# A change to a kernel

A Trainium2 kernel in raw Bass. Each change is traced through the code before it is run; then its result is given, and at the end why.

## The inputs

From the reference program:

~~~python
kernel_name = 'mk_conv_seq_d4_conv_nhwc512_r4_6b8c22'
~~~

The reference program's inputs, by name, type and shape:

~~~text
x: float32 [8, 16, 16, 128]
L0_conv_gn_gamma: float32 [128]
L0_conv_gn_beta: float32 [128]
L0_conv_wq: float32 [128, 128]
L0_conv_bq: float32 [128]
L0_conv_wk: float32 [128, 128]
L0_conv_bk: float32 [128]
L0_conv_wv: float32 [128, 128]
L0_conv_bv: float32 [128]
L1_conv_Wq: float32 [128, 16]
L1_conv_bq: float32 [16]
L1_conv_Wk: float32 [128, 16]
L1_conv_bk: float32 [16]
L1_conv_Wv: float32 [128, 128]
L1_conv_bv: float32 [128]
L1_conv_gamma: float32 [1]
L2_conv_Wb: float32 [128, 16]
L2_conv_Wc: float32 [128, 16]
L2_conv_Wd: float32 [128, 128]
L2_conv_gamma: float32 [1]
L3_conv_w_q: float32 [128, 128]
L3_conv_b_q: float32 [128]
L3_conv_w_k: float32 [128, 128]
L3_conv_b_k: float32 [128]
L3_conv_w_v: float32 [128, 128]
L3_conv_b_v: float32 [128]
L3_conv_w_o: float32 [128, 128]
L3_conv_b_o: float32 [128]
~~~

## The kernel

This version passes the check below. Parts that the changes do not touch are left out, as marked.

~~~python
import numpy as np
import concourse.bass as bass
from concourse import mybir
from contextlib import ExitStack
IMAGES, SIDE, C = 8, 16, 128
TOK = SIDE * SIDE
TILES = TOK // 128
GROUPS = 16
GN_EPS = 1e-3
DQK = C // 8
HEADS, DH = 8, 16
PSIDE = SIDE // 2
# ... lines 13 to 18 left out
PAIRS = HEADS // 2
BANKS = 8
BLK_ROWS = 128 // SIDE
HALF = IMAGES // 2
# ... lines 23 to 34 left out
    for part in range(PARTS):
# ... lines 36 to 38 left out
def arrange(i):
# ... lines 40 to 58 left out
    for part in range(PARTS):
        bkv3[STRIP * part:STRIP * part + HEADS] = pair(i["L3_conv_b_k"], i["L3_conv_b_v"]).reshape(HEADS, 128)
    return [
# ... lines 62 to 65 left out
         "gamma1": everywhere(i["L1_conv_gamma"]), "gamma2": everywhere(i["L2_conv_gamma"]), "bq3": bq3.T},
        {"w1qk": qk1, "w1v": i["L1_conv_Wv"], "w2qk_turned": turned2, "w2v": i["L2_conv_Wd"]},
        {"w3q": strips(i["L3_conv_w_q"]), "w3o": i["L3_conv_w_o"], "bo3": everywhere(i["L3_conv_b_o"]), "bkv3": bkv3,
         "w3kv": pair(i["L3_conv_w_k"], i["L3_conv_w_v"]).reshape(128, HEADS * 128)},
    ]
# ... lines 71 to 77 stand in the diff
        def sb(name, shape, dt=f32):
            return ctx.enter_context(nc.sbuf_tensor(name, shape, dt))
        def sem(name):
            return ctx.enter_context(nc.semaphore(name))
        CONST_F, CONST_B, W0, W12, W3 = range(5)
        packed = [sb(f"packed{n}", [128, ap.shape[1]], bf16 if n == CONST_B else f32) for n, (ap, _) in enumerate(packs)]
        part = {name: packed[n][:, a:b] for n, (_, where) in enumerate(packs) for name, (a, b) in where.items()}
        ident, group_avg, inv_count = part["ident"], part["group_avg"], part["inv_count"]
        mask_l, mask_r = part["mask_left"][0:BLK_ROWS + 1, :], part["mask_right"][0:BLK_ROWS + 1, :]
        chunk_of = part["chunk_of"][0:STRIP * PARTS, :]
# ... lines 88 to 94 stand in the diff
        prob = [sb(f"prob{g}", [128, TILES, 512]) for g in range(IMAGES)]
        probT = [sb(f"probT{g}", [128, TILES, 512]) for g in range(IMAGES)]
        negmax = [sb(f"negmax{g}", [128, TILES, HEADS]) for g in range(IMAGES)]
        total = [sb(f"total{g}", [128, TILES]) for g in range(IMAGES)]
        inv = [sb(f"inv{g}", [128, TILES, HEADS]) for g in range(IMAGES)]
        stats = sb("stats", [128, IMAGES, 2, 3])
        means = sb("means", [128, IMAGES])
# ... lines 102 to 107 stand in the diff
        q2v = [probT[g][:, 1, :] for g in range(IMAGES)]
# ... lines 109 to 139 stand in the diff
        def psum(kind, layer, g=0):
            return bank[place[kind, layer, g] % BANKS]
        def filled_by(kind, layer, g=0):
            return filled[place[kind, layer, g] % BANKS], 1
        def drained_by(kind, layer, g=0):
            return drained[place[kind, layer, g] % BANKS], 1
        def count(kind, layer, g=0):
            return place[kind, layer, g] // BANKS + 1
        def wait_filled(eng, kind, layer, g=0):
            eng.wait_ge(filled[place[kind, layer, g] % BANKS], count(kind, layer, g))
        def wait_drained(eng, kind, layer, g=0):
            eng.wait_ge(drained[place[kind, layer, g] % BANKS], count(kind, layer, g))
        def view(ap, n):
            return ap.rearrange("p (n f) -> p n f", n=n)
        s_packed = [sem(f"packed_loaded{n}") for n in range(len(packs))]
        s_x = [sem(f"x_loaded{g}") for g in range(IMAGES)]
        s_y = sem("y_stored")
        s_half, s_zero, s_ones, s_bkv = sem("half_set"), sem("zeros_set"), sem("ones_set"), sem("kv_bias_step")
        s_gated, s_bias = sem("gates_applied"), sem("biases_scaled")
        s_norm, s_moments, s_rstd, s_factors, s_normed = (sem(n) for n in (
            "norm_step", "channel_moments", "inverse_deviations", "norm_factors", "x_normed"))
        s_qk1 = sem("qk1_ready")
# ... lines 162 to 188 stand in the diff
                wait_drained(sp, "y", 3, g)
                sp.dma_start(out_v[g], y[g][:, :, :]).then_inc(s_y, 16)
            sp.wait_ge(s_y, 16 * IMAGES)
        @block.gpsimd
# ... lines 193 to 241 stand in the diff
                act.wait_ge(s_factors, g // HALF + 1)
                last = nc.scalar.activation(xT[g][:, :], view(psum("xT", 0, g - g % 2)[:, :], 2)[:, g % 2, :], ACT.Identity,
                                            bias=shift_gn[:, g:g + 1], scale=scale_gn[:, g:g + 1])
                last.then_inc(*(drained_by("xT", 0, g - 1) if g % 2 else (s_normed, 1)))
            def values(layer, g):
                kind = "v" if layer == 0 else "qkv"
                wait_filled(act, kind, layer, g)
# ... lines 249 to 251 left out
                elif layer == 1:
                    act.wait_ge(s_qk1, g + 1)
                    last = nc.scalar.activation(v[g][:, :, :], view(ps[:, TOK:], TILES), ACT.Copy)
                else:
                    last = nc.scalar.activation(q2v[g], ps[:, :], ACT.Copy)
# ... lines 257 to 263 stand in the diff
                last.then_inc(*drained_by("scores", layer, g))
            def kv_strips(g):
                for k in range(2):
                    wait_filled(act, f"kv{k}", 3, g)
                    for b in range(DVE_STRIPS, STRIPS):
                        if b == STRIPS - 1:
                            act.wait_ge(s_strips, g + k + 1)
                        last = nc.scalar.activation(*kv_strip(g, k, b), ACT.Copy)
                    last.then_inc(*drained_by(f"kv{k}", 3, g))
            def queries3(g):
                wait_filled(act, "q", 3, g)
                for a in range(HALVES):
                    last = nc.scalar.activation(qT[g][:, a, :], psum("q", 3, g)[:, TOK * a:TOK * a + TOK], ACT.Identity,
                                                bias=part["bq3"][:, a:a + 1], scale=float(DH) ** -0.5)
                last.then_inc(*drained_by("q", 3, g))
            def values3(g):
                wait_filled(act, "vd", 3, g)
                ps = psum("vd", 3, g)[:, 0:2 * PAIRS * STRIP].rearrange("p (i e) -> p i e", e=STRIP)
                vd = vdiag[g // 2][:, :, :, :].rearrange("p (i two) c e -> p i two c e", two=2)
                for c2 in range(2):
                    for odd in range(2):
# ... lines 285 to 329 stand in the diff
            def link(ins):
                ins.then_inc(s_norm, 1)
                steps[0] += 1
                dve.wait_ge(s_norm, steps[0])
# ... lines 334 to 340 stand in the diff
                link(nc.vector.tensor_tensor(spread[:, at, :], stats[:, at, :, 1],
                                             means[:, at].unsqueeze(2).broadcast_to([128, HALF, 2]), ALU.subtract))
# ... lines 343 to 348 stand in the diff
            def factors(g):
                at = slice(g, g + HALF)
                dve.wait_ge(s_packed[W0], 16)
                dve.wait_ge(s_rstd, g // HALF + 1)
                link(nc.vector.tensor_scalar(scale_gn[:, at], var_gn[:, at], part["gn_gamma"], None, ALU.mult))
                link(nc.vector.tensor_tensor(means[:, at], means[:, at], scale_gn[:, at], ALU.mult))
                nc.vector.tensor_scalar(shift_gn[:, at], means[:, at], -1.0, part["gn_beta"], ALU.mult, ALU.add).then_inc(s_factors, 1)
            def prepare():
                nc.vector.tensor_scalar(part["bv1"], part["bv1"], part["gamma1"], None, ALU.mult).then_inc(s_bias, 1)
                nc.vector.tensor_scalar(part["bq3"], part["bq3"], float(DH) ** -0.5, None, ALU.mult).then_inc(s_bias, 1)
                dve.wait_ge(s_packed[W3], 16)
                nc.vector.tensor_copy(bkv3_parts[:, :], bkv3).then_inc(s_bkv, 1)
                done = 1
                for k in range(1, PARTS):
                    for at in (slice(STRIP * p, STRIP * p + STRIP) for p in range(k, PARTS)):
                        dve.wait_ge(s_bkv, done)
                        nc.vector.tensor_tensor(bkv3[at], bkv3[at], bkv3_parts[at, :], ALU.subtract).then_inc(s_bkv, 1)
                        dve.wait_ge(s_bkv, done + 1)
# ... lines 367 to 377 stand in the diff
                    ps = psum("qk", 0, g)
                    nc.vector.tensor_scalar(qT[g][:, 0, :], ps[:, 0:TOK], part["bq0"], float(C) ** -0.5, ALU.add, ALU.mult)
                    nc.vector.tensor_scalar(qT[g][:, 1, :], ps[:, TOK:], part["bk0"], None, ALU.add).then_inc(*drained_by("qk", 0, g))
                if layer == 1:
                    wait_filled(dve, "qkv", 1, g)
                    ps = psum("qkv", 1, g)
                    nc.vector.tensor_scalar(qT[g][0:DQK, 0, :], ps[0:DQK, 0:TOK], part["bq1"][0:DQK], 0.0, ALU.add, ALU.max)
                    nc.vector.tensor_scalar(qT[g][0:DQK, 1, :], ps[STRIP:STRIP + DQK, 0:TOK], part["bk1"][0:DQK], 0.0,
                                            ALU.add, ALU.max).then_inc(s_qk1, 1)
            def maxima(layer, g):
                wait_filled(dve, "scores", layer, g)
                nc.vector.tensor_reduce(out=negmax[g][:, :, 0], in_=view(psum("scores", layer, g)[:, 0:TILES * keys_of(layer)], TILES),
                                        op=ALU.max, axis=AX.X, negate=True).then_inc(s_max, 1)
# ... lines 391 to 397 stand in the diff
                wait_filled(dve, "o", layer, g)
                ps = psum("o", layer, g)[:, 0:TOK]
                if layer < 2:
                    last = nc.vector.scalar_tensor_tensor(out=xT[g][:, :], in0=ps, scalar=part[("bv0", "bv1")[layer]],
                                                          in1=xT[g][:, :], op0=ALU.add, op1=ALU.add)
                else:
                    last = nc.vector.tensor_tensor(xT[g][:, :], ps, xT[g][:, :], ALU.add)
                last.then_inc(*drained_by("o", layer, g))
            def scores3(g, t):
                wait_filled(dve, f"scores{t}", 3, g)
                s3 = view(psum(f"scores{t}", 3, g)[:, :], HEADS)
                nc.vector.tensor_reduce(out=negmax[g][:, t, :], in_=s3, op=ALU.max, axis=AX.X, negate=True).then_inc(s_max3, 1)
                dve.wait_ge(s_max3, TILES * g + t + 1)
                nc.vector.tensor_tensor(view(prob[g][:, t, :], HEADS), s3,
                                        negmax[g][:, t, :].unsqueeze(2).broadcast_to([128, HEADS, KEYS]), ALU.add)\
                    .then_inc(*drained_by(f"scores{t}", 3, g))
            def outputs3(g):
                wait_filled(dve, "pv", 3, g)
                pv = psum("pv", 3, g)[:, 0:TILES * HEADS * (DH + 1)].rearrange("p (c e) -> p c e", e=DH + 1)
                inv3 = inv[g][:, :, :].rearrange("p t c -> p (t c)")
                nc.vector.reciprocal(inv3, pv[:, :, DH]).then_inc(s_inv3, 1)
                dve.wait_ge(s_inv3, g + 1)
# ... lines 420 to 475 stand in the diff
            def begin(kind, layer, g=0):
                b, n = place[kind, layer, g] % BANKS, count(kind, layer, g)
                if n > 1:
                    pe.wait_ge(drained[b], n - 1)
                return bank[b]
            def averages(kind, g, of):
# ... lines 482 to 484 left out
                last.then_inc(*filled_by(kind, 0, g))
            def project(layer, g):
                if layer == 0 and g % 2 == 0:
                    pe.wait_ge(s_normed, g // 2 + 1)
                elif layer == 0:
                    wait_drained(pe, "xT", 0, g - 1)
                else:
                    wait_drained(pe, "o", layer - 1, g)
                kind = ("qk", "qkv", "qkv")[layer]
                ps = begin(kind, layer, g)
                if layer == 0:
                    mm(ps[:, 0:TOK], part["w0q"], xT[g][:, :], start=True, stop=True)
                    mm(ps[:, TOK:], part["w0k"], xT[g][:, :], start=True, stop=True).then_inc(*filled_by(kind, layer, g))
# ... lines 498 to 503 left out
                last.then_inc(*filled_by(kind, layer, g))
            def values0(g):
                ps = begin("v", 0, g)
                for t in range(TILES):
                    last = mm(ps[:, C * t:C * t + C], xT[g][:, 128 * t:128 * t + 128], part["w0v"], start=True, stop=True)
                last.then_inc(*filled_by("v", 0, g))
            def score(layer, g):
                if layer == 1:
                    pe.wait_ge(s_qk1, g + 1)
                else:
                    wait_drained(pe, ("qk", "qkv", "qkv")[layer], layer, g)
# ... lines 515 to 517 left out
                for t in range(TILES):
                    at = slice(128 * t, 128 * t + 128)
                    if layer == 1:
                        mm(ps[:, at], q[:, at], k[:, at], start=True, stop=False)
                        last = mm(ps[:, at], mask_l, mask_r, start=False, stop=True)
                    else:
                        last = mm(ps[:, TOK * t:TOK * t + TOK], q[:, at], k, start=True, stop=True)
                last.then_inc(*filled_by("scores", layer, g))
# ... lines 526 to 532 stand in the diff
            def apply(layer, g):
                wait_drained(pe, ("v", "qkv", "qkv")[layer], layer, g)
                wait_drained(pe, "probT", layer, g)
                vals = q2v[g][:, TOK:].rearrange("p (t c) -> p t c", c=C) if layer == 2 else v[g][:, :, :]
# ... lines 537 to 543 left out
                last.then_inc(*filled_by("o", layer, g))
            def keys_values3(g):
                pe.wait_ge(s_pool, (g + 2) * POOL_STEPS)
                half = HEADS // 2
                for k in range(2):
                    ps = begin(f"kv{k}", 3, g)
                    mm(ps[:, :], bkv3_parts[:, :], chunk_of[:, 512 * k:512 * k + 512], start=True, stop=False, skip_group_check=True)
                    for c in range(half * k, half * k + half):
                        at = 128 * (c % half)
# ... lines 553 to 555 left out
                    last.then_inc(*filled_by(f"kv{k}", 3, g))
            def queries3(g):
                ps = begin("q", 3, g)
                for a in range(HALVES):
                    last = mm(ps[:, TOK * a:TOK * a + TOK], part["w3q"][:, 128 * a:128 * a + 128], xT[g][:, :], start=True, stop=True)
                last.then_inc(*filled_by("q", 3, g))
            def turn_values3(g):
                wait_drained(pe, "kv0", 3, g)
                wait_drained(pe, "kv1", 3, g)
                ps = begin("vd", 3, g)
                for i in range(2 * PAIRS):
                    last = transpose(ps[:, STRIP * i:STRIP * i + STRIP], kdiag[g // 2][0:STRIP, 0, 128 * i:128 * i + 128],
                                     ident[0:STRIP, 0:STRIP])
                last.then_inc(*filled_by("vd", 3, g))
            def score3(g, t):
# ... lines 571 to 578 left out
                last.then_inc(*filled_by(f"scores{t}", 3, g))
            def turn_prob3(g, t):
                pe.wait_ge(s_exp3, TILES * g + t + 1)
                ps = begin(f"probT{t}", 3, g)
                for p in range(PAIRS):
                    last = transpose(ps[:, 128 * p:128 * p + 128], prob[g][:, t, 128 * p:128 * p + 128], ident)
                last.then_inc(*filled_by(f"probT{t}", 3, g))
            def apply3(g):
                wait_drained(pe, "vd", 3, g - g % 2)
                ps = begin("pv", 3, g)
                for t in range(TILES):
                    wait_drained(pe, f"probT{t}", 3, g)
                    for p in range(PAIRS):
                        for s in range(STRIPS):
                            at = (t * PAIRS + p) * 2 * (DH + 1)
# ... lines 594 to 597 left out
                last.then_inc(*filled_by("pv", 3, g))
            def turn_output3(g):
                wait_drained(pe, "pv", 3, g)
                ps = begin("oT", 3, g)
                for t in range(TILES):
                    last = transpose(ps[:, 128 * t:128 * t + 128], o_tok[g][:, t, :], ident)
                last.then_inc(*filled_by("oT", 3, g))
            def out3(g):
                wait_drained(pe, "oT", 3, g)
                ps = begin("y", 3, g)
                for t in range(TILES):
# ... lines 609 to 676 stand in the diff
    import concourse.bacc as _bacc
    from concourse import mybir as _mybir
    from concourse.bass_utils import run_bass_kernel_spmd as _run
    nc = _bacc.Bacc("TRN2", target_bir_lowering=False, num_devices=1)
# ... lines 681 to 683 left out
    packs = []
    for n, group in enumerate(groups):
        where, at = {}, 0
# ... lines 687 to 693 left out
        packs.append((nc.dram_tensor(f"in_pack{n}_dram", a.shape, _mybir.dt.from_np(a.dtype), kind="ExternalInput").ap(), where))
# ... lines 695 to 699 left out
~~~

## The check

Each version is built for the chip and then run in the instruction-level simulator with its race detector on. The run must end, and the outputs must be finite and agree with the reference within bounds. A version can fail by a data race, a semaphore race, a deadlock, NaN or inf, wrong values, a read of memory that it has not written, or a refusal by the build. The simulator fills memory that was never written with NaN and refuses most reads of bytes that still belong to an earlier tile. The race detector takes semaphore waits and drains, with what follows from them, as order. Queue order serves between TensorE's matmuls and transposes, except in the row-tile case below; on another engine it does not order a compute instruction's write after an earlier compute instruction's read, whatever the distance. It also counts as data races, when nothing orders them, two engines on one PSUM bank and 32-partition quadrant, reads included; two matmuls from different row tiles of one tiling mode into one bank and quadrant; and two Pool instructions in which different Q7 cores both read or both write the same 16 partitions, the cores being counted from each operand's start partition. A wait on an engine's compute instruction covers its earlier compute instructions. Most reads of SBUF or PSUM bytes last written under another tensor's name are refused, padding included.

## Change 1, to the kernel above

~~~diff
--- before.py
+++ after.py
@@ -71,7 +71,7 @@
 def build(nc, x, packs, out):
     f32, bf16 = mybir.dt.float32, mybir.dt.bfloat16
     ALU, ACT, AX = mybir.AluOpType, mybir.ActivationFunctionType, mybir.AxisListType
-    x_v = x.rearrange("b (t a) w c -> b (a w) t c", t=TILES)
+    x_v = x.rearrange("b (t a) w c -> (a w) b t c", t=TILES)
     out_v = out.rearrange("b (t a) w c -> b (a w) t c", t=TILES)
     ctx = ExitStack()
     with ctx:
@@ -88,7 +88,8 @@
         bkv3 = part["bkv3"][0:STRIP * PARTS, :]
         bkv3_parts = sb("bkv3_parts", [STRIP * PARTS, 128], bf16)
         w2g = sb("w2g", [128, C])
-        x_in = [sb(f"x_in{g}", [128, TILES, C]) for g in range(IMAGES)]
+        x_all = sb("x_all", [128, IMAGES, TILES, C])
+        x_in = [x_all[:, g] for g in range(IMAGES)]
         xT = [sb(f"xT{g}", [128, TOK]) for g in range(IMAGES)]
         qT = [sb(f"qT{g}", [128, 2, TOK]) for g in range(IMAGES)]
         v = [sb(f"v{g}", [128, TILES, C]) for g in range(IMAGES)]
@@ -102,6 +103,7 @@
         spread = sb("spread", [128, IMAGES, 2])
         scale_gn, shift_gn = sb("scale_gn", [128, IMAGES]), sb("shift_gn", [128, IMAGES])
         var_gn, neg_half = sb("var_gn", [128, IMAGES]), sb("neg_half", [128, HALF])
+        warm = sb("warm", [128, 1])
         poolT = [sb(f"poolT{i}", [128, 2, PSIDE, PSIDE]) for i in range(IMAGES // 2)]
         kdiag = [sb(f"kdiag{i}", [128, STRIPS, 2 * HEADS * KEYS]) for i in range(IMAGES // 2)]
         vdiag = [sb(f"vdiag{i}", [128, 2 * HEADS, 2, DH + 1]) for i in range(IMAGES // 2)]
@@ -109,31 +111,29 @@
         poolW = [prob[g][:, 0, 0:SIDE * PSIDE].rearrange("p (h w) -> p h w", w=PSIDE) for g in range(IMAGES)]
         o_tok, oT, y = v, [qT[g][:, 0, :] for g in range(IMAGES)], x_in
         bank = [ctx.enter_context(nc.psum_tensor(f"bank{b}", [128, 512], f32)) for b in range(BANKS)]
-        A, B = range(0, HALF), range(HALF, IMAGES)
-        stages = [("project", 0, A), ("project", 0, B)]
-        for layer in range(3):
-            following = [("project", layer + 1)] if layer < 2 else [("kvq", 3)]
-            stages += [("score", layer, A)] if layer == 0 else []
-            stages += [("score", layer, B)] if layer == 0 else []
-            stages += [("apply", layer, A), (*following[0], A), ("apply", layer, B)]
-            stages += [("score", layer + 1, A), ("project", layer + 1, B), ("score", layer + 1, B)] if layer < 2 else []
-        stages += [("score3", 3, A), ("kvq", 3, B), ("apply3", 3, A), ("score3", 3, B), ("out3", 3, A), ("apply3", 3, B),
-                   ("out3", 3, B)]
-        order = [("xT", 0, g) for g in range(0, IMAGES, 2)]
-        order += [(kind, 0, g) for g in (0, HALF) for kind in ("group mean", "group var")]
-        order += [("w2g", 2, 0)]
-        for stage, layer, images in stages:
-            kinds = {"project": (("qk",), ("v",)) if layer == 0 else (("qkv",),), "score": (("scores",),),
-                     "apply": (("probT",), ("o",)), "score3": (("scores0", "scores1"),),
-                     "apply3": (("probT0", "probT1"), ("pv",)), "out3": (("oT",), ("y",))}
-            if stage == "kvq":
-                for g in images[::2]:
-                    order += [("kv0", 3, g), ("kv1", 3, g), ("q", 3, g), ("q", 3, g + 1)]
-                continue
-            if stage == "score3":
-                order += [("vd", 3, g) for g in images[::2]]
-            for together in kinds[stage]:
-                order += [(kind, layer, g) for g in images for kind in together]
+        steps = [("norm", 0, 0), ("qk", 0, 4), ("v", 0, 4), ("scores", 0, 4), ("scale", 0, 3), ("probT", 0, 3), ("o", 0, 3)]
+        for layer in (1, 2):
+            steps += [("qkv", layer, 3), ("scores", layer, 3), ("scale", layer, 2), ("probT", layer, 3), ("o", layer, 2)]
+        steps += [("pool", 3, 0), ("kv", 3, 3), ("q", 3, 1), ("vd", 3, 2), ("scores3", 3, 1), ("probT3", 3, 4), ("pv", 3, 3),
+                  ("oT", 3, 3), ("y", 3, 2)]
+        due, start = [], 0
+        for n, (kind, layer, distance) in enumerate(steps):
+            start += distance
+            for g in range(IMAGES):
+                if kind not in ("kv", "vd"):
+                    due.append((start + g, -n, kind, layer, g))
+                elif g % 2:
+                    due.append((start + g, -n, kind, layer, g - 1))
+        sequence = [task[2:] for task in sorted(due)]
+        sequence.insert(sequence.index(("qkv", 1, 0)), ("setup", 1, 0))
+        sequence.insert(sequence.index(("scores", 2, 0)), ("setup", 2, 0))
+        order = [("xT", 0, 0), ("xT", 0, 2)]
+        order += [("group mean", 0, 0), ("xT", 0, 4), ("group var", 0, 0), ("xT", 0, 6)]
+        order += [("group mean", 0, HALF), ("group var", 0, HALF), ("w2g", 2, 0)]
+        parts_of = {"kv": ("kv0", "kv1"), "scores3": ("scores0", "scores1"), "probT3": ("probT0", "probT1"),
+                    "norm": (), "scale": (), "pool": (), "setup": ()}
+        for step, layer, g in sequence:
+            order += [(kind, layer, g) for kind in parts_of.get(step, (step,))]
         place = {tile: n for n, tile in enumerate(order)}
         filled = [sem(f"filled{b}") for b in range(BANKS)]
         drained = [sem(f"drained{b}") for b in range(BANKS)]
@@ -162,27 +162,26 @@
         s_max, s_inv, s_scaled0, s_scaled1 = (sem(n) for n in ("max_ready", "inv_ready", "prob0_scaled", "prob1_scaled"))
         s_pool = sem("pool_step")
         s_strips, s_max3, s_exp3, s_inv3 = sem("kdiag_strips"), sem("max3_ready"), sem("exp3_ready"), sem("inv3_ready")
-        def unit(layer, g):
-            return layer * IMAGES + g + 1
+        def nth(step, layer, g):
+            return [(s, l, n) for s, l, n in sequence if s == step].index((step, layer, g)) + 1
         def keys_of(layer):
             return 128 if layer == 1 else TOK
         def kv_strip(g, k, b):
             at, half = slice(STRIP * b, STRIP * b + STRIP), HEADS // 2
             to = kdiag[g // 2][at, b, :].rearrange("p (j c m) -> p c j m", c=HEADS, m=HKEY)[:, half * k:half * k + half, :, :]
             return to, psum(f"kv{k}", 3, g)[at, :].rearrange("p (c j m) -> p c j m", c=half, m=HKEY)
-        LAG = 2
         POOL_STEPS = 5
         KV_BIAS_STEPS = 1 + PARTS * (PARTS - 1)
         DVE_STRIPS = 2
-        EARLY = 2
+        EARLY, LATE = 2, 2
         block = ctx.enter_context(nc.Block())
         def clear_kdiag(eng, g):
             at = slice(g % 2 * HEADS * KEYS, (g % 2 + 1) * HEADS * KEYS)
             eng.memset(kdiag[g // 2][:, :, at], 0.0).then_inc(s_zero, 1)
         @block.sync
         def _(sp):
-            for g in range(0, IMAGES, 2):
-                sp.dma_start(x_in[g][:, :, :], x_v[g]).then_inc(s_x[g], 16)
+            for g in range(0, IMAGES, 4):
+                sp.dma_start(x_all[:, g:g + 2], x_v[:, g:g + 2]).then_inc(s_x[g], 16)
             sp.dma_start(packed[W12][:, :], packs[W12][0]).then_inc(s_packed[W12], 16)
             sp.dma_start(packed[CONST_B][:, :], packs[CONST_B][0]).then_inc(s_packed[CONST_B], 16)
             for g in range(IMAGES):
@@ -193,49 +192,48 @@
         def _(pool):
             nc.gpsimd.memset(neg_half[:, :], -0.5).then_inc(s_half, 1)
             pool.wait_ge(s_half, 1)
-            for g in range(EARLY):
+            for g in range(EARLY, IMAGES - LATE):
                 clear_kdiag(nc.gpsimd, g)
             for n in range(2):
                 wait_drained(pool, "group var", 0, n * HALF)
                 at = slice(n * HALF, (n + 1) * HALF)
                 nc.gpsimd.tensor_tensor(var_gn[:, at], var_gn[:, at], neg_half[:, :], ALU.pow).then_inc(s_rstd, 1)
-            for g in range(2 * EARLY, IMAGES):
-                clear_kdiag(nc.gpsimd, g)
             pool.wait_ge(s_packed[W12], 16)
             pool.wait_ge(s_packed[W0], 16)
             for w, gate in (("w1v", "gamma1"), ("w2v", "gamma2")):
                 nc.gpsimd.tensor_scalar(part[w], part[w], part[gate], None, ALU.mult).then_inc(s_gated, 1)
-            for i in range(IMAGES // 2):
-                nc.gpsimd.memset(vdiag[i][:, :, :, :], 0.0).then_inc(s_zero, 1)
-            for stage, layer, images in stages:
-                for g in images:
-                    if stage == "score":
-                        pool.wait_ge(s_inv, unit(layer, g))
-                        p = prob[g][:, 1, 0:keys_of(layer)]
-                        nc.gpsimd.tensor_tensor(p, p, inv[g][:, 1, 0:1].broadcast_to([128, keys_of(layer)]), ALU.mult)\
-                            .then_inc(s_scaled1, 1)
-                    if stage == "kvq":
-                        wait_drained(pool, "o", 2, g)
-                        xi = xT[g][:, :].rearrange("p (h w) -> p h w", w=SIDE)
-                        w, p = poolW[g], poolT[g // 2][:, g % 2, :, :]
-                        first = g * POOL_STEPS
-                        nc.gpsimd.tensor_tensor(w[:, :, :], xi[:, :, 0::2], xi[:, :, 1::2], ALU.add).then_inc(s_pool, 1)
-                        pool.wait_ge(s_pool, first + 1)
-                        nc.gpsimd.tensor_tensor(w[:, :, 0:PSIDE - 1], w[:, :, 0:PSIDE - 1], xi[:, :, 2::2], ALU.add)\
-                            .then_inc(s_pool, 1)
-                        pool.wait_ge(s_pool, first + 2)
-                        nc.gpsimd.tensor_tensor(p, w[:, 0::2, :], w[:, 1::2, :], ALU.add).then_inc(s_pool, 1)
-                        pool.wait_ge(s_pool, first + 3)
-                        nc.gpsimd.tensor_tensor(p[:, 0:PSIDE - 1, :], p[:, 0:PSIDE - 1, :], w[:, 2::2, :], ALU.add).then_inc(s_pool, 1)
-                        pool.wait_ge(s_pool, first + 4)
-                        nc.gpsimd.tensor_tensor(p, p, view(inv_count, PSIDE), ALU.mult).then_inc(s_pool, 1)
+            for step, layer, g in sequence:
+                if step == "scale":
+                    pool.wait_ge(s_inv, nth("scale", layer, g))
+                    p = prob[g][:, 1, 0:keys_of(layer)]
+                    nc.gpsimd.tensor_tensor(p, p, inv[g][:, 1, 0:1].broadcast_to([128, keys_of(layer)]), ALU.mult)\
+                        .then_inc(s_scaled1, 1)
+                if step == "setup" and layer == 1:
+                    for late in range(IMAGES - LATE, IMAGES):
+                        clear_kdiag(nc.gpsimd, late)
+                    for i in range(IMAGES // 2):
+                        nc.gpsimd.memset(vdiag[i][:, :, :, :], 0.0).then_inc(s_zero, 1)
+                if step == "pool":
+                    wait_drained(pool, "o", 2, g)
+                    xi = xT[g][:, :].rearrange("p (h w) -> p h w", w=SIDE)
+                    w, p = poolW[g], poolT[g // 2][:, g % 2, :, :]
+                    first = g * POOL_STEPS
+                    nc.gpsimd.tensor_tensor(w[:, :, :], xi[:, :, 0::2], xi[:, :, 1::2], ALU.add).then_inc(s_pool, 1)
+                    pool.wait_ge(s_pool, first + 1)
+                    nc.gpsimd.tensor_tensor(w[:, :, 0:PSIDE - 1], w[:, :, 0:PSIDE - 1], xi[:, :, 2::2], ALU.add)\
+                        .then_inc(s_pool, 1)
+                    pool.wait_ge(s_pool, first + 2)
+                    nc.gpsimd.tensor_tensor(p, w[:, 0::2, :], w[:, 1::2, :], ALU.add).then_inc(s_pool, 1)
+                    pool.wait_ge(s_pool, first + 3)
+                    nc.gpsimd.tensor_tensor(p[:, 0:PSIDE - 1, :], p[:, 0:PSIDE - 1, :], w[:, 2::2, :], ALU.add).then_inc(s_pool, 1)
+                    pool.wait_ge(s_pool, first + 4)
+                    nc.gpsimd.tensor_tensor(p, p, view(inv_count, PSIDE), ALU.mult).then_inc(s_pool, 1)
         @block.scalar
         def _(act):
             act.dma_start(packed[CONST_F][:, :], packs[CONST_F][0]).then_inc(s_packed[CONST_F], 16)
-            for g in range(1, IMAGES, 2):
-                act.dma_start(x_in[g][:, :, :], x_v[g]).then_inc(s_x[g], 16)
-                if g == 3:
-                    act.dma_start(packed[W0][:, :], packs[W0][0]).then_inc(s_packed[W0], 16)
+            for g in range(2, IMAGES, 4):
+                act.dma_start(x_all[:, g:g + 2], x_v[:, g:g + 2]).then_inc(s_x[g], 16)
+            act.dma_start(packed[W0][:, :], packs[W0][0]).then_inc(s_packed[W0], 16)
             act.dma_start(packed[W3][:, :], packs[W3][0]).then_inc(s_packed[W3], 16)
             def normalise(g):
                 wait_filled(act, "xT", 0, g - g % 2)
@@ -257,7 +255,7 @@
                 last.then_inc(*drained_by(kind, layer, g))
             def exponentials(layer, g):
                 keys = keys_of(layer)
-                act.wait_ge(s_max, unit(layer, g))
+                act.wait_ge(s_max, nth("scores", layer, g))
                 for t in range(TILES):
                     last = nc.scalar.activation(prob[g][:, t, 0:keys], psum("scores", layer, g)[:, keys * t:keys * t + keys],
                                                 ACT.Exp, bias=negmax[g][:, t, 0:1], accum_out=total[g][:, t:t + 1])
@@ -285,45 +283,42 @@
                         last = nc.scalar.activation(vd[KEYS * c2:KEYS * c2 + KEYS, :, odd, c2, 0:DH],
                                                     ps[KEYS * odd:KEYS * odd + KEYS, :, DH:], ACT.Copy)
                 last.then_inc(*drained_by("vd", 3, g))
-            for g in range(IMAGES):
-                normalise(g)
-            for stage, layer, images in stages:
-                if stage == "project":
-                    for g in images:
-                        values(layer, g)
-                if stage == "score":
-                    for g in images:
-                        exponentials(layer, g)
-                if stage == "apply":
-                    keys = keys_of(layer)
-                    for g in images:
-                        wait_filled(act, "probT", layer, g)
-                        nc.scalar.activation(probT[g][:, 0, 0:TILES * keys], psum("probT", layer, g)[:, 0:TILES * keys], ACT.Copy)\
-                            .then_inc(*drained_by("probT", layer, g))
-                if stage == "kvq":
-                    act.wait_ge(s_zero, IMAGES + IMAGES // 2)
-                    act.wait_ge(s_bias, 2)
-                    for g in images[::2]:
-                        kv_strips(g)
-                        queries3(g)
-                        queries3(g + 1)
-                if stage == "score3":
-                    for g in images[::2]:
-                        values3(g)
-                    for g in images:
-                        for t in range(TILES):
-                            wait_drained(act, f"scores{t}", 3, g)
-                            nc.scalar.activation(prob[g][:, t, :], prob[g][:, t, :], ACT.Exp).then_inc(s_exp3, 1)
-                if stage == "apply3":
-                    for g in images:
-                        for t in range(TILES):
-                            wait_filled(act, f"probT{t}", 3, g)
-                            nc.scalar.activation(probT[g][:, t, :], psum(f"probT{t}", 3, g)[:, :], ACT.Copy)\
-                                .then_inc(*drained_by(f"probT{t}", 3, g))
-                if stage == "out3":
-                    for g in images:
-                        wait_filled(act, "oT", 3, g)
-                        nc.scalar.activation(oT[g], psum("oT", 3, g)[:, 0:TOK], ACT.Copy).then_inc(*drained_by("oT", 3, g))
+            act.wait_ge(s_packed[CONST_F], 16)
+            nc.scalar.activation(warm[:, :], ident[:, 0:1], ACT.Exp)
+            for step, layer, g in sequence:
+                if step == "norm":
+                    normalise(g)
+                if step in ("v", "qkv"):
+                    values(layer, g)
+                if step == "scores":
+                    exponentials(layer, g)
+                if step == "probT":
+                    wait_filled(act, "probT", layer, g)
+                    keys = TILES * keys_of(layer)
+                    nc.scalar.activation(probT[g][:, 0, 0:keys], psum("probT", layer, g)[:, 0:keys], ACT.Copy)\
+                        .then_inc(*drained_by("probT", layer, g))
+                if step == "kv":
+                    if g == 0:
+                        act.wait_ge(s_zero, IMAGES + IMAGES // 2)
+                    kv_strips(g)
+                if step == "q":
+                    if g == 0:
+                        act.wait_ge(s_bias, 2)
+                    queries3(g)
+                if step == "vd":
+                    values3(g)
+                if step == "scores3":
+                    for t in range(TILES):
+                        wait_drained(act, f"scores{t}", 3, g)
+                        nc.scalar.activation(prob[g][:, t, :], prob[g][:, t, :], ACT.Exp).then_inc(s_exp3, 1)
+                if step == "probT3":
+                    for t in range(TILES):
+                        wait_filled(act, f"probT{t}", 3, g)
+                        nc.scalar.activation(probT[g][:, t, :], psum(f"probT{t}", 3, g)[:, :], ACT.Copy)\
+                            .then_inc(*drained_by(f"probT{t}", 3, g))
+                if step == "oT":
+                    wait_filled(act, "oT", 3, g)
+                    nc.scalar.activation(oT[g], psum("oT", 3, g)[:, 0:TOK], ACT.Copy).then_inc(*drained_by("oT", 3, g))
         @block.vector
         def _(dve):
             steps = [0]
@@ -334,7 +329,7 @@
             def moments(g):
                 wait_filled(dve, "xT", 0, g - g % 2)
                 nc.vector.bn_stats(stats[:, g, :, :], view(psum("xT", 0, g - g % 2)[:, :], 2)[:, g % 2, :]).then_inc(s_moments, 1)
-            def variances(g):
+            def deviations(g):
                 at = slice(g, g + HALF)
                 wait_filled(dve, "group mean", 0, g)
                 link(nc.vector.tensor_scalar(means[:, at], psum("group mean", 0, g)[:, 0:HALF], 0.5, None, ALU.mult))
@@ -343,6 +338,8 @@
                 link(nc.vector.tensor_tensor(spread[:, at, :], spread[:, at, :], spread[:, at, :], ALU.mult))
                 nc.vector.scalar_tensor_tensor(out=spread[:, at, :], in0=stats[:, at, :, 2], scalar=2.0 / TOK, in1=spread[:, at, :],
                                                op0=ALU.mult, op1=ALU.add).then_inc(*drained_by("group mean", 0, g))
+            def variances(g):
+                at = slice(g, g + HALF)
                 wait_filled(dve, "group var", 0, g)
                 nc.vector.tensor_scalar(var_gn[:, at], psum("group var", 0, g)[:, 0:HALF], 0.5, GN_EPS, ALU.mult, ALU.add)\
                     .then_inc(*drained_by("group var", 0, g))
@@ -367,11 +364,12 @@
                         nc.vector.tensor_copy(bkv3_parts[at, :], bkv3[at]).then_inc(s_bkv, 1)
                         done += 2
                 assert done == KV_BIAS_STEPS
+                dve.wait_ge(s_bias, 2)
+            def ones():
+                dve.wait_ge(s_zero, IMAGES + IMAGES // 2)
                 for i in range(IMAGES // 2):
-                    dve.wait_ge(s_zero, IMAGES + i + 1)
                     for c2 in range(2):
                         nc.vector.memset(vdiag[i][KEYS * c2:KEYS * c2 + KEYS, :, c2, DH:DH + 1], 1.0).then_inc(s_ones, 1)
-                dve.wait_ge(s_bias, 2)
             def queries_keys(layer, g):
                 if layer == 0:
                     wait_filled(dve, "qk", 0, g)
@@ -391,7 +389,7 @@
             def scale_prob(layer, g):
                 wait_drained(dve, "scores", layer, g)
                 nc.vector.reciprocal(inv[g][:, :, 0], total[g][:, :]).then_inc(s_inv, 1)
-                dve.wait_ge(s_inv, unit(layer, g))
+                dve.wait_ge(s_inv, nth("scale", layer, g))
                 p = prob[g][:, 0, 0:keys_of(layer)]
                 nc.vector.tensor_scalar(p, p, inv[g][:, 0, 0:1], None, ALU.mult).then_inc(s_scaled0, 1)
             def update(layer, g):
@@ -420,56 +418,49 @@
                 nc.vector.tensor_tensor(o_tok[g][:, :, :].rearrange("p t (c d) -> p (t c) d", d=DH), pv[:, :, 0:DH],
                                         inv3.unsqueeze(2).broadcast_to([128, TILES * HEADS, DH]), ALU.mult)\
                     .then_inc(*drained_by("pv", 3, g))
-            for g in range(EARLY, 2 * EARLY):
+            for g in range(EARLY):
                 clear_kdiag(nc.vector, g)
-            for g in A:
+            for g in range(HALF):
                 moments(g)
+            deviations(0)
+            moments(HALF)
+            moments(HALF + 1)
             variances(0)
-            for g in B:
-                moments(g)
+            moments(HALF + 2)
+            moments(HALF + 3)
             factors(0)
+            deviations(HALF)
             variances(HALF)
             factors(HALF)
             wait_filled(dve, "w2g", 2)
             nc.vector.tensor_copy(w2g[:, :], psum("w2g", 2)[:, 0:C]).then_inc(*drained_by("w2g", 2))
-            for stage, layer, images in stages:
-                if stage == "project":
-                    for g in images:
-                        queries_keys(layer, g)
-                    if layer == 0 and images is B:
-                        prepare()
-                if stage == "score":
-                    for g in images:
-                        maxima(layer, g)
-                        if g - LAG in images:
-                            scale_prob(layer, g - LAG)
-                    for g in images[HALF - LAG:]:
-                        scale_prob(layer, g)
-                if stage == "apply":
-                    for g in images:
-                        update(layer, g)
-                if stage == "kvq":
-                    if images is A:
-                        dve.wait_ge(s_zero, IMAGES + IMAGES // 2)
-                    for g in images[::2]:
-                        for k in range(2):
-                            wait_filled(dve, f"kv{k}", 3, g)
-                            for b in range(DVE_STRIPS):
-                                last = nc.vector.tensor_copy(*kv_strip(g, k, b))
-                            last.then_inc(s_strips, 1)
-                if stage == "score3":
-                    for g in images:
-                        for t in range(TILES):
-                            scores3(g, t)
-                if stage == "apply3":
-                    for g in images:
-                        outputs3(g)
-                if stage == "out3":
-                    for g in images:
-                        wait_filled(dve, "y", 3, g)
-                        nc.vector.tensor_tensor(y[g][:, :, :], view(psum("y", 3, g)[:, 0:TOK], TILES),
-                                                part["bo3"].unsqueeze(1).broadcast_to([128, TILES, C]), ALU.add)\
-                            .then_inc(*drained_by("y", 3, g))
+            for step, layer, g in sequence:
+                if step in ("qk", "qkv"):
+                    queries_keys(layer, g)
+                if step == "setup":
+                    (prepare, ones)[layer - 1]()
+                if step == "scores":
+                    maxima(layer, g)
+                if step == "scale":
+                    scale_prob(layer, g)
+                if step == "o":
+                    update(layer, g)
+                if step == "kv":
+                    for k in range(2):
+                        wait_filled(dve, f"kv{k}", 3, g)
+                        for b in range(DVE_STRIPS):
+                            last = nc.vector.tensor_copy(*kv_strip(g, k, b))
+                        last.then_inc(s_strips, 1)
+                if step == "scores3":
+                    for t in range(TILES):
+                        scores3(g, t)
+                if step == "pv":
+                    outputs3(g)
+                if step == "y":
+                    wait_filled(dve, "y", 3, g)
+                    nc.vector.tensor_tensor(y[g][:, :, :], view(psum("y", 3, g)[:, 0:TOK], TILES),
+                                            part["bo3"].unsqueeze(1).broadcast_to([128, TILES, C]), ALU.add)\
+                        .then_inc(*drained_by("y", 3, g))
         @block.tensor
         def _(pe):
             mm, transpose = nc.tensor.matmul, nc.tensor.transpose
@@ -526,7 +517,7 @@
             def turn_prob(layer, g):
                 ps = begin("probT", layer, g)
                 for t, scaled in enumerate((s_scaled0, s_scaled1)):
-                    pe.wait_ge(scaled, unit(layer, g))
+                    pe.wait_ge(scaled, nth("scale", layer, g))
                     for k in range(keys_of(layer) // 128):
                         last = transpose(ps[:, TOK * k + 128 * t:TOK * k + 128 * t + 128], prob[g][:, t, 128 * k:128 * k + 128], ident)
                 last.then_inc(*filled_by("probT", layer, g))
@@ -609,68 +600,70 @@
                     mm(ps[:, C * t:C * t + C], oT[g][:, 128 * t:128 * t + 128], part["w3o"], start=True, stop=False)
                     last = mm(ps[:, C * t:C * t + C], xT[g][:, 128 * t:128 * t + 128], ident, start=False, stop=True)
                 last.then_inc(*filled_by("y", 3, g))
-            pe.wait_ge(s_packed[CONST_F], 16)
-            for g in range(IMAGES):
+            def turn_images(g):
                 pe.wait_ge(s_x[g], 16)
-                ps = begin("xT", 0, g - g % 2)
-                for t in range(TILES):
-                    last = transpose(view(ps[:, :], 2)[:, g % 2, 128 * t:128 * t + 128], x_in[g][:, t, :], ident)
-                if g % 2:
-                    last.then_inc(*filled_by("xT", 0, g - 1))
-            for g in (0, HALF):
+                ps = begin("xT", 0, g)
+                for n in range(2 * TILES):
+                    last = transpose(ps[:, 128 * n:128 * n + 128], x_in[g + n // TILES][:, n % TILES, :], ident)
+                last.then_inc(*filled_by("xT", 0, g))
+            def group_means(g):
                 pe.wait_ge(s_moments, g + HALF)
                 averages("group mean", g, stats[:, g:g + HALF, :, 1])
+            def group_variances(g):
                 wait_drained(pe, "group mean", 0, g)
                 averages("group var", g, spread[:, g:g + HALF, :])
+            pe.wait_ge(s_packed[CONST_F], 16)
+            turn_images(0)
+            turn_images(2)
+            group_means(0)
+            turn_images(4)
+            group_variances(0)
+            turn_images(6)
+            group_means(HALF)
+            group_variances(HALF)
             pe.wait_ge(s_packed[W12], 16)
             turned = part["w2qk_turned"][0:DQK, :]
             mm(begin("w2g", 2)[:, 0:C], turned[:, 0:C], turned[:, C:], start=True, stop=True).then_inc(*filled_by("w2g", 2))
             pe.wait_ge(s_packed[W0], 16)
-            for stage, layer, images in stages:
-                if stage == "project":
-                    if layer == 1:
+            for step, layer, g in sequence:
+                if step in ("qk", "qkv"):
+                    if step == "qkv" and g == 0:
                         pe.wait_ge(s_gated, 2)
-                    if layer == 2:
                         wait_drained(pe, "w2g", 2)
-                    for g in images:
-                        project(layer, g)
-                    for g in images if layer == 0 else ():
-                        values0(g)
-                if stage == "score":
-                    if layer == 1:
+                    project(layer, g)
+                if step == "v":
+                    values0(g)
+                if step == "scores":
+                    if layer == 1 and g == 0:
                         pe.wait_ge(s_packed[CONST_B], 16)
-                    for g in images:
-                        score(layer, g)
-                if stage == "apply":
-                    for g in images:
-                        turn_prob(layer, g)
-                    for g in images:
-                        apply(layer, g)
-                if stage == "kvq":
-                    pe.wait_ge(s_packed[W3], 16)
-                    pe.wait_ge(s_bkv, KV_BIAS_STEPS)
-                    for g in images[::2]:
-                        keys_values3(g)
-                        queries3(g)
-                        queries3(g + 1)
-                if stage == "score3":
-                    for g in images[::2]:
-                        turn_values3(g)
-                    for g in images:
-                        for t in range(TILES):
-                            score3(g, t)
-                if stage == "apply3":
-                    pe.wait_ge(s_ones, IMAGES)
-                    for g in images:
-                        for t in range(TILES):
-                            turn_prob3(g, t)
-                    for g in images:
-                        apply3(g)
-                if stage == "out3":
-                    for g in images:
-                        turn_output3(g)
-                    for g in images:
-                        out3(g)
+                    score(layer, g)
+                if step == "probT":
+                    turn_prob(layer, g)
+                if step == "o":
+                    apply(layer, g)
+                if step == "kv":
+                    if g == 0:
+                        pe.wait_ge(s_packed[W3], 16)
+                        pe.wait_ge(s_bkv, KV_BIAS_STEPS)
+                    keys_values3(g)
+                if step == "q":
+                    queries3(g)
+                if step == "vd":
+                    turn_values3(g)
+                if step == "scores3":
+                    for t in range(TILES):
+                        score3(g, t)
+                if step == "probT3":
+                    for t in range(TILES):
+                        turn_prob3(g, t)
+                if step == "pv":
+                    if g == 0:
+                        pe.wait_ge(s_ones, IMAGES)
+                    apply3(g)
+                if step == "oT":
+                    turn_output3(g)
+                if step == "y":
+                    out3(g)
 def kernel(**inputs):
     import numpy as _np
     import ml_dtypes as _mld
~~~

### Trace

1. Hunks, in the diff's order.
   - `x_v` is regrouped to `(a w) b t c`.
   - `x_in` becomes slices of one `x_all`; `warm` [128, 1] is added.
   - `stages` is replaced by a skewed `sequence`, which redefines `order`, `place` and every bank.
   - `unit` becomes `nth`, indexing `s_max`, `s_inv`, `s_scaled0` and `s_scaled1`.
   - The SP and ACT queues load two images per DMA into `s_x[0,2,4,6]`.
   - Pool clears kdiag 2..5 early and 6, 7 with vdiag at setup 1. DVE clears 0 and 1.
   - ACT adds the warm Exp and walks `sequence`.
   - DVE splits `variances`, and `ones` leaves `prepare`.
   - PE gets `turn_images` and `group_means`, and moves its one-time waits to `g == 0`.

2. Input DMA. `x_all[:, g:g+2]` and `x_v[:, g:g+2]` are both [128, 2, 2, 128], and `(a w)` has one stride of C. SP loads 0 and 4, ACT loads 2 and 6. `turn_images(g)` waits `s_x[g]` and reads `x_in[g + n // TILES][:, n % TILES, :]`, images g and g+1, into columns 128n, as before. `y` writes the same tensor much later, behind PE's `filled`. This closes.

3. Warm Exp. It reads `ident`, after `act.wait_ge(s_packed[CONST_F], 16)`, and nothing reads `warm`. The added space is one column. Closed.

4. Prologue banks: xT0=0, xT2=1, mean0=2, xT4=3, var0=4, xT6=5, mean4=6, var4=7, w2g=bank 0 at count 2.
   - PE order is xT0, xT2, mean0, xT4, var0, xT6, mean4, var4.
   - DVE order is moments 0..3, deviations(0), moments 4, 5, variances(0), moments 6, 7, factors(0), and then the second half. Each DVE `filled` wait names something PE issues without needing a later DVE step.
   - `group_means(4)` needs `s_moments` 8, which moments(7) gives before deviations(4).
   - w2g waits `drained[0]` at 1, from normalise(1), which needs only factors(0). There is no cycle.
   - moments(4) writes stats column 4 while deviations(0) reads 0..3, so they are disjoint. ACT reads an xT bank only after `s_factors`, which follows that half's moments.

5. Start times: qk 4, v 8, scores0 12, scale 15, probT 18, o 21; layer 1 at 24, 27, 29, 32, 34; layer 2 at 37, 40, 42, 45, 47; pool 47, kv 50, q 51, vd 53, scores3 54, probT3 58, pv 61, oT 64, y 66. At equal time the later kind comes first. Each non-zero distance puts a producer earlier.
   - Can the zero distance of pool deadlock? pool(g) is placed just before o(2,g), adjacent. Pool waits there for `drained_by("o", 2, g)`. That needs scale(2,g), five units earlier on Pool. No PE task before o(2,g) needs a later Pool instruction, so this is no cycle.

6. Bank reuse. PE at place p waits for the drain of p-8. Every sequence tile is drained within its own step by ACT or DVE. First trips: qk0 is place 9, bank 1, needing norm(3); qk2 is bank 3, needing norm(5); v0 is place 13, bank 5, needing norm(7) at time 7. All are earlier. Fills and drains of one bank alternate by these waits, so increments are ordered across engines.

7. Counters. `nth("scores", ...)` and `nth("scale", ...)` count positions in the list every engine walks, so interleaved layers keep the right values. `s_qk1`, `s_pool`, `s_max3`, `s_exp3` and `s_inv3` go by g, and each kind is visited in rising g. `s_strips` waits g+k+1 against two increments per pair: values 1, 2, then 3, 4, and at last 7, 8.

8. q(0) at time 51 comes before kv(0), also due at 51 (g=1). The W3 wait on PE sits under kv, yet `queries3(0)` reads `part["w3q"]`. Is that load unordered?
   - DVE `prepare` at setup 1 does `dve.wait_ge(s_packed[W3], 16)`. PE later waits on DVE results such as `s_scaled0` of layer 1. The DMA is therefore ordered before q(0) by waits. It closes.

9. The same inversion: `queries3(g)` has no wait on update(2,g), which writes xT[g]. Previously kv's `s_pool` wait came first. Each g is tested.
   - g=0: probT(2,5) at 50 waits scale(2,5), issued on DVE at 47 after o(2,0). A wait on an engine's compute instruction covers its earlier compute instructions. g=1 and g=2 are covered likewise by probT(2,6) and probT(2,7).
   - g=3: kv(2) at 53 waits `s_pool` 20, and pool(3) waited o(2,3).
   - g=4: tiles after o(2,4) are probT6, q1, o5, probT7, q2, kv0, kv1, o6. The eighth, o6, reuses its bank and waits its drain at 53, before q(4) at 55.
   - g=5: kv(4) at 55 waits `s_pool` 30. g=6: tiles after o6 are scores0, scores1, vd, q3, o7, scores0, scores1, q4, and q4 waits the drain. g=7: kv(6) at 57 precedes q(7) at 58.
   All eight are ordered.

10. scores3(0) at 54 now precedes vd(0), whose waits covered kdiag. `score3`'s waits (lines 571-578) are left out. Does a printed wait order kdiag?
    - kv0(0) is followed by kv1, o4, probT6, q1, o5, probT7, q2, then kv0(2), eighth, which waits its drain; kv1(2) waits kv1(0). Both are at 53.
    - kv(2) is reused by scores3(1) at 55. kv(4) is reused by q6 and kv0(6) at 57. kv(6) is reused by probT3(1) at 59, before scores3(6) at 60.
    The ACT drain itself waited `s_strips`, covering DVE. Ordered without the unseen lines.

11. Zeroing: 2 on DVE, 4+2 kdiag and 4 vdiag on Pool make 12, which is `IMAGES + IMAGES // 2`. Every wait asks for the total, so unordered increments are harmless. DVE waits in `ones` before any kv copy. ACT waits at kv g=0, before vd(0) at 54. PE waits `s_ones` 8, matching 4×2 memsets.

12. Biases and gates: ACT waits `s_bias` 2 at q(0). DVE waits it in `prepare` before update(1). PE waits `s_gated` and w2g at the first qkv.

13. Reuse across layers.
    - prob, total and negmax of layer 1 are written after scale(0,g) and probT(0,g): scores(1,g) is at 27+g against 15+g and 18+g. ACT waits `s_max`, which follows them on DVE.
    - poolW in prob is written after o(2,g). DVE scores3 follows PE's `s_pool` wait.
    - q2v in probT and o_tok in v are overwritten only after a later PE fill of the same image.
    - The qkv bank at layer 1 is read by DVE, then by ACT after `s_qk1`.

14. Forecast: no fault was found. The riskiest new access is `queries3(g)` on xT[g] ahead of kv for even g. For g=4 it is closed by `pe.wait_ge(drained[b], n - 1)` in the o(2,6) fill. A remaining doubt is left-out lines that might use removed names. The version is expected to pass.

Verdict before the run: it passes the check (chance of passing: 84 in 100).

### Result

The version passed the check.

## Why change 1 passed

A near version deadlocked:

~~~text
DeadlockException: Deadlock detected!
simulate(): machine quiescent with 38 timeline(s) still parked — deadlock:
  core 0 I-1097: parked on SemWait { wait: SyncWait { sync_type: semaphore, id: 111, ant_name: Some("drained3"), wait_mode: sem_ge_imm, wait_value: Some(1), wait_reg: None }, receive_overhead_ns: 29 }
  core 0 I-245: parked on SemWait { wait: SyncWait { sync_type: semaphore, id: 105, ant_name: Some("filled5"), wait_mode: sem_ge_imm, wait_value: Some(2), wait_reg: None }, receive_overhead_ns: 8 }
[cut]
~~~

From that version to this one:

~~~diff
--- before.py
+++ after.py
@@ -112,5 +112,5 @@
         o_tok, oT, y = v, [qT[g][:, 0, :] for g in range(IMAGES)], x_in
         bank = [ctx.enter_context(nc.psum_tensor(f"bank{b}", [128, 512], f32)) for b in range(BANKS)]
-        steps = [("norm", 0, 0), ("qk", 0, 0), ("v", 0, 4), ("scores", 0, 4), ("scale", 0, 3), ("probT", 0, 3), ("o", 0, 3)]
+        steps = [("norm", 0, 0), ("qk", 0, 4), ("v", 0, 4), ("scores", 0, 4), ("scale", 0, 3), ("probT", 0, 3), ("o", 0, 3)]
         for layer in (1, 2):
             steps += [("qkv", layer, 3), ("scores", layer, 3), ("scale", layer, 2), ("probT", layer, 3), ("o", layer, 2)]
~~~

It holds because the ACT queue normalises images 4 to 7 before it first blocks on a PE result that needs their banks. The prologue puts xT for images 4 and 5 in bank 3 and for 6 and 7 in bank 5. `qk` 2 is place 11 (bank 3) and `v` 0 is place 13 (bank 5).

With `("qk", 0, 4), ("v", 0, 4)`, `v` starts at 8, after norm 7 at time 7. `normalise(5)` and `normalise(7)` have then issued and can release those banks.

In the near version `("qk", 0, 0)` starts `v` at 4. The sort by `-n` puts `v` 0 ahead of norm 4 on ACT. `values(0, 0)` waits for bank 5's second fill. PE reaches that fill only after `qk` 2, which waits in `begin` for bank 3's first drain, owed by `normalise(5)` behind `values(0, 0)`.

The message shows this pair: `drained3` wait 1 (I-1097) and `filled5` wait 2 (I-245). It does not name the engines; PE and ACT are likely.

The deciding rule comes from the code: an engine issues its stream in the order of `sequence`, and `pe.wait_ge(drained[b], n - 1)` guards each bank. A chip run of either version: not run.

The trace in hindsight. Step 6 decided it: `qk2 is bank 3, needing norm(5); v0 is place 13, bank 5, needing norm(7) at time 7`. Recounted, these places, banks and times are right, and in the near version's message `qk2` on bank 3 is the `drained3` wait and `v0` on bank 5 is the tile that the `filled5` wait asks for. Step 14 ranked `queries3(g)` on xT[g] as the riskiest access instead. Its eight-image ordering in step 9 and the kv reuse counts in step 10 also recount correctly. Step 10 avoided the left-out lines of `score3`. The pass settles step 14's doubt about removed names in left-out lines, for this build.

To carry over. When a skewed schedule also assigns rotating PSUM banks, replay the warm-up on each queue: the instructions that drain the prologue's banks must come before that queue's first wait on a tile whose producer sits behind a reuse of those banks.
